# A change to a kernel

A Trainium2 kernel in raw Bass. Each change is traced through the code before it is run; then its result is given, and at the end why.

## The kernel

This version passes the check below.

~~~python
from contextlib import ExitStack
import concourse.bass as bass
from concourse import mybir
F32 = mybir.dt.float32
BF16 = mybir.dt.bfloat16
I32 = mybir.dt.int32
U8 = mybir.dt.uint8
ALU = mybir.AluOpType
ACT = mybir.ActivationFunctionType
AX_X = mybir.AxisListType.X
P = 128
MASKED = -1e30
ALL_MASKED = -5e29
RSQRT_MAGIC = 0x5F3759DF
EPS = 1e-5
TOP_K = 2
ROW_BUFS = 4
SOFT_BUFS = 3
def dims(x, ctx, w_gate, wi_0):
    B, S, D = x.shape
    E, M = w_gate.shape[1], wi_0.shape[2]
    tokens = B * S
    return dict(
        B=B, S=S, D=D, H=ctx.shape[2], E=E, M=M, tokens=tokens, KT=S // P, NT=tokens // P,
        DC=D // P, MC=M // P, ROW=D + E,
        TILES=(TOP_K * tokens + E * (P - 1)) // P,
    )
def gated_attention_moe(nc, x, ctx_in, mask_st, mask_bt, g_attn, g_ffn, wq, bq, wk, bk,
                        w_gate, wi_0, wi_1, wo, out, rows):
    n = dims(x, ctx_in, w_gate, wi_0)
    B, S, D, H, E, M = (n[k] for k in ("B", "S", "D", "H", "E", "M"))
    tokens, KT, NT, DC, MC, ROW, TILES = (n[k] for k in ("tokens", "KT", "NT", "DC", "MC", "ROW", "TILES"))
    scale = float(H) ** -0.5
    PAIRS = TOP_K * NT
    LOOPS = (TILES - 3) // ROW_BUFS
    assert H == P and D == 512 and M == 256 and 1 + LOOPS * ROW_BUFS + 2 == TILES
    with ExitStack() as ctx:
        def sb(name, shape, dt=F32):
            return ctx.enter_context(nc.sbuf_tensor(name, shape, dt))
        def sem(name):
            return ctx.enter_context(nc.semaphore(name))
        bank = [ctx.enter_context(nc.psum_tensor(f"bank{i}", [P, 512], F32)) for i in range(8)]
        ident = sb("ident", [P, P])
        ident_h = sb("ident_h", [P, P], BF16)
        batch_sel = sb("batch_sel", [B, B, P], BF16)
        below = sb("below", [P, P], BF16)
        ones = sb("ones", [P, P], BF16)
        lane_row = sb("lane_row", [P, P])
        tile_row = sb("tile_row", [P, TILES])
        tile_from1 = sb("tile_from1", [P, TILES])
        pair_first = sb("pair_first", [P, TOP_K, NT])
        lane = sb("lane", [P, 1])
        expert_m = sb("expert_m", [P, E])
        step_row = sb("step_row", [P, NT])
        zero_rows = sb("zero_rows", [P, ROW])
        wqk = sb("wqk", [P, 2, P])
        wqkT = sb("wqkT", [P, 2, P])
        bqk = sb("bqk", [P, 2])
        gates = sb("gates", [P, 2])
        tgates = sb("tgates", [P, 2])
        wg_sb = sb("wg_sb", [P, DC, E])
        wgc = sb("wgc", [P, DC, E])
        mean_of = sb("mean_of", [P, P])
        wi_sb = sb("wi_sb", [P, E, DC, 2 * M])
        wo_sb = sb("wo_sb", [P, E, MC, D])
        m8 = sb("m8", [P, KT, S], U8)
        kp8 = sb("kp8", [B, S], U8)
        mask_s = sb("mask_s", [P, KT, S], BF16)
        mask_b = sb("mask_b", [B, S], BF16)
        x_sb = sb("x_sb", [P, B, KT, S])
        c_sb = sb("c_sb", [P, B, KT, P])
        cT = sb("cT", [P, S])
        qkT = sb("qkT", [P, 2, 2, S])
        prob = sb("prob", [P, SOFT_BUFS, KT, S])
        x1T = sb("x1T", [P, 2, DC, P])
        stats = sb("stats", [P, 8, 6])
        mv = sb("mv", [P, 2, NT, 2])
        veps = sb("veps", [P, 2, NT])
        guess = sb("guess", [P, 2, NT])
        tmp = sb("tmp", [P, 2, NT])
        rstd = sb("rstd", [P, 2, NT])
        shift = sb("shift", [P, NT])
        smax = sb("smax", [P, NT])
        esc = sb("esc", [P, NT])
        ebi = sb("ebi", [P, NT])
        esum = sb("esum", [P, NT])
        live = sb("live", [P, NT])
        coef = sb("coef", [P, NT])
        logit = sb("logit", [P, NT, E])
        cand = sb("cand", [P, NT, E])
        eq = sb("eq", [P, NT, E])
        best = sb("best", [P, 2, NT])
        which = sb("which", [P, NT])
        gap = sb("gap", [P, NT])
        tgap = sb("tgap", [P, NT])
        table_trial = sb("table_trial", [P, 1])
        share = sb("share", [P, 2, NT])
        wparts = sb("wparts", [P, 2, NT, E])
        wtok = sb("wtok", [P, NT, E])
        chose = sb("chose", [P, TOP_K, NT, E])
        chosen = sb("chosen", [P, E, NT], BF16)
        total = sb("total", [P, E, NT])
        incl = sb("incl", [P, E * NT])
        count = sb("count", [P, E])
        cmp_c = sb("cmp_c", [P, E, NT])
        ntile = sb("ntile", [P, E])
        tend = sb("tend", [P, E])
        adj = sb("adj", [P, E])
        before = sb("before", [P, E])
        place = sb("place", [P, E, NT])
        old_c = c_sb[:, :, :, :].rearrange("p b k h -> p (b k h)")
        pick = old_c[:, 0:PAIRS * E].rearrange("p (c i e) -> p c i e", c=TOP_K, e=E)
        pos = sb("pos", [P, PAIRS])
        pos_i = sb("pos_i", [P, PAIRS], I32)
        hi_i = sb("hi_i", [P, PAIRS], I32)
        hi = sb("hi", [P, PAIRS])
        lo = sb("lo", [P, PAIRS])
        row_free = sb("row_free", [P, TILES])
        slot_row = sb("slot_row", [P, TILES], I32)
        cmp_t = old_c[:, PAIRS * E:PAIRS * E + TILES * E].rearrange("p (t e) -> p t e", e=E)
        eid = sb("eid", [P, TILES])
        eid_i = sb("eid_i", [P, TILES], I32)
        is_exp = old_c[:, (PAIRS + TILES) * E:(PAIRS + 2 * TILES) * E].rearrange("p (t e) -> p t e", e=E)
        gidx = sb("gidx", [P, ROW_BUFS], I32)
        sidx = sb("sidx", [P, 2], I32)
        old_prob = prob[:, :, :, :].rearrange("p a k d -> p (a k d)")
        xg_end = ROW_BUFS * ROW
        xg = old_prob[:, 0:xg_end].rearrange("p (q n) -> p q n", q=ROW_BUFS)
        def reuse(start, width):
            return old_prob[:, xg_end + start:xg_end + start + 2 * width].rearrange("p (a n) -> p a n", a=2)
        at_lane = old_prob[:, KT * S:KT * S + PAIRS * P // 2].bitcast(BF16).rearrange("p (c l) -> p c l", l=P)
        old_x = x_sb[:, 0].rearrange("p k d -> p (k d)")
        at_tile = old_x[:, 0:PAIRS * TILES // 2].bitcast(BF16).rearrange("p (c t) -> p c t", t=TILES)
        tile_val = x_sb[:, 1].rearrange("p k d -> p (k d)")[:, 0:PAIRS * TILES].bitcast(BF16)\
            .rearrange("p (a c t) -> p a c t", a=2, t=TILES)
        xgT = reuse(0, D)
        y_sb = reuse(2 * D, D)
        gate = reuse(4 * D, M)
        inter = reuse(4 * D + 2 * M, M)
        interT = reuse(4 * D + 4 * M, M)
        wdump = sb("wdump", [P, 2, E])
        wslot = sb("wslot", [P, 2])
        ps_score, ps_mask = bank[0:2], bank[2:4]
        ps_cT, ps_q, ps_k = bank[4], bank[5], bank[4]
        ps_xT = bank[6]
        ps_logit = bank[7]
        ps_within, ps_total, ps_slot = bank[0], bank[1], bank[4]
        ps_h, ps_gT, ps_iT, ps_y = bank[0:2], bank[2:4], bank[4:6], bank[6:8]
        s_wqk = sem("wqk_loaded")
        s_b = sem("biases_loaded")
        s_wg = sem("router_weights_loaded")
        s_gl = sem("gates_loaded")
        s_m8 = sem("mask_loaded")
        s_kp = sem("padding_mask_loaded")
        s_x = [sem(f"x_loaded_{i}") for i in range(B + 1)]
        s_c = [sem(f"ctx_loaded_{b}") for b in range(B)]
        s_big = sem("expert_weights_loaded")
        s_const = sem("constants_made")
        s_bconst = sem("routing_constants_made")
        s_pool = sem("pool_step")
        s_tg = sem("gates_squashed")
        s_ms = sem("mask_addends_made")
        s_mb = sem("padding_addends_made")
        s_wT = sem("wqk_transposed")
        s_wTc = sem("wqk_copied")
        s_cT = sem("ctx_transposed")
        s_cTc = sem("ctx_copied")
        s_q = sem("q_projected")
        s_k = sem("k_projected")
        s_qc = sem("q_biased")
        s_kc = sem("k_biased")
        s_sc = sem("scores_and_mask_made")
        s_t1 = sem("scores_taken")
        s_t2 = sem("mask_taken")
        s_dve = sem("dve_step")
        s_aff = sem("exp_operands_ready")
        s_e = sem("exp_done")
        s_coef = sem("coefficients_ready")
        s_x1 = sem("x1_done_by_vector")
        s_x1p = sem("x1_done_by_pool")
        s_gs = sem("rsqrt_guessed")
        s_sh = sem("norm_operands_ready")
        s_cm = sem("router_means_made")
        s_wgc = sem("router_weights_centred")
        s_shv = sem("last_norm_operands_ready")
        s_xn = sem("xn_done")
        s_xT = sem("x1_transposed")
        s_xTc = sem("x1T_copied")
        s_lg = sem("logits_made")
        s_best = sem("top2_found")
        s_gap = sem("gap_ready")
        s_tgap = sem("gap_squashed")
        s_wt = sem("token_weights_ready")
        s_x1st = [sem(f"x1_stored_{b}") for b in range(B)]
        s_xnst = [sem(f"xn_stored_{b}") for b in range(B)]
        s_wst = sem("token_weights_stored")
        s_zst = sem("padding_stored")
        s_ch = sem("chosen_ready")
        s_rank = sem("ranks_made")
        s_lo = sem("slots_ready")
        s_at = sem("pair_tiles_placed")
        s_ln = sem("pair_lanes_placed")
        s_lane = sem("slot_lanes_ready")
        s_oh = sem("lane_onehots_ready")
        s_sl = sem("pair_summed")
        s_slot = sem("slot_rows_ready")
        s_eid = sem("tile_experts_ready")
        s_g = [sem(f"rows_gathered_{i}") for i in range(ROW_BUFS)]
        s_gT = sem("rows_transposed")
        s_gTc = sem("rowsT_copied")
        s_h = sem("hidden_made")
        s_gate = sem("gate_done")
        s_ws = sem("slot_weight_ready")
        s_in = sem("inter_done")
        s_iT = sem("inter_transposed")
        s_iTc = sem("interT_copied")
        s_y = sem("y_made")
        s_yc = sem("y_copied")
        s_sct = sem("y_scattered")
        s_gi = sem("gather_index_ready")
        s_si = sem("scatter_index_ready")
        s_pass = sem("waits_passed")
        block = ctx.enter_context(nc.Block())
        out_v = out[0:tokens, :].rearrange("(b k p) d -> b p k d", b=B, p=P)
        xn_v = rows[0:tokens, 0:D].rearrange("(b k p) d -> b p k d", b=B, p=P)
        wt_v = rows[0:tokens, D:ROW].rearrange("(i p) e -> p i e", p=P)
        LAG = KT + 2
        NORM_GROUPS = [(KT * b, KT * (b + 1)) for b in range(B - 1)] + [(NT - KT, NT - 2)]
        def await_x1(eng, b, k):
            if k == KT - 1:
                eng.wait_ge(s_x1p, b + 1)
            else:
                eng.wait_ge(s_x1, (KT - 1) * b + k + 1)
        def tiles(t, b):
            return t[:, b * KT:(b + 1) * KT]
        @block.sync
        def _(sp):
            half = KT // 2
            x0 = x[0].rearrange("(k p) d -> p k d", p=P)
            sp.dma_start(wqk[:, 0, :], wq).then_inc(s_wqk, 16)
            for b in range(B):
                sp.dma_start(c_sb[:, b], ctx_in[b].rearrange("(k p) h -> p k h", p=P)).then_inc(s_c[b], 16)
                if b == 0:
                    for i in range(2):
                        sp.dma_start(x_sb[:, 0, i * half:(i + 1) * half], x0[:, i * half:(i + 1) * half, :])\
                          .then_inc(s_x[i], 16)
                    sp.dma_start(m8[:, :, :], mask_st.rearrange("(k p) t -> p k t", p=P)).then_inc(s_m8, 16)
                else:
                    sp.dma_start(x_sb[:, b], x[b].rearrange("(k p) d -> p k d", p=P)).then_inc(s_x[b + 1], 16)
            for e in range(E):
                sp.dma_start(wi_sb[:, e, :, 0:M], wi_0[e].rearrange("(c p) m -> p c m", p=P)).then_inc(s_big, 16)
                sp.dma_start(wi_sb[:, e, :, M:2 * M], wi_1[e].rearrange("(c p) m -> p c m", p=P)).then_inc(s_big, 16)
                sp.dma_start(wo_sb[:, e, :, :], wo[e].rearrange("(c p) d -> p c d", p=P)).then_inc(s_big, 16)
            for b in range(B):
                await_x1(sp, b, KT - 2)
                await_x1(sp, b, KT - 1)
                sp.dma_start(out_v[b], x_sb[:, b]).then_inc(s_x1st[b], 16)
                sp.wait_ge(s_xn, KT * (b + 1))
                sp.dma_start(xn_v[b], prob[:, b % SOFT_BUFS]).then_inc(s_xnst[b], 16)
        @block.gpsimd
        def _(pool):
            step = [0]
            def link(ins):
                step[0] += 1
                ins.then_inc(s_pool, 1)
                pool.wait_ge(s_pool, step[0])
            def eye(t, pattern, fill=1.0, compare=ALU.not_equal):
                return pool.affine_select(out=t, in_=t, compare_op=compare, fill=fill, base=0, pattern=pattern,
                                          channel_multiplier=-1)
            pool.memset(batch_sel[:, :, :], 0.0)
            pool.memset(ident_h[:, :], 0.0)
            link(pool.memset(ident[:, :], 0.0))
            eye(ident[:, :], [[1, P]]).then_inc(s_const, 1)
            pool.memset(mean_of[:, :], 1.0 / D)
            eye(ident_h[:, :], [[1, P]])
            eye(batch_sel[:, :, :], [[1, B], [0, P]]).then_inc(s_const, 1)
            pool.dma_start(kp8[:, :], mask_bt).then_inc(s_kp, 16)
            pool.dma_start(gates[:, 0:1], g_attn.partition_broadcast(P)).then_inc(s_gl, 16)
            pool.dma_start(gates[:, 1:2], g_ffn.partition_broadcast(P)).then_inc(s_gl, 16)
            pool.iota(expert_m[:, :], [[1, E]], base=-E, channel_multiplier=0, allow_small_or_imprecise_dtypes=True)
            link(pool.memset(below[:, :], -1.0))
            pool.affine_select(out=below[:, :], in_=below[:, :], compare_op=ALU.is_ge, fill=0.0, base=0, pattern=[[-1, P]],
                               channel_multiplier=1)
            pool.memset(ones[:, :], 1.0)
            for t, pattern, base, mult in (
                (lane_row, [[1, P]], 0, 0), (tile_row, [[1, TILES]], 0, 0), (tile_from1, [[1, TILES]], 1, 0),
                (step_row, [[P, NT]], 0, 0), (pair_first, [[0, TOP_K], [P, NT]], -tokens, 0),
                (lane, [[0, 1]], 0, 1),
            ):
                pool.iota(t[:], pattern, base=base, channel_multiplier=mult, allow_small_or_imprecise_dtypes=True)
            link(pool.memset(zero_rows[:, :], 0.0))
            pool.dma_start(rows[tokens:tokens + P, :], zero_rows[:, :]).then_inc(s_zst, 16)
            pool.dma_start(out[tokens:tokens + P, :], zero_rows[:, 0:D]).then_inc(s_zst, 16)
            pool.memset(pos_i[:, :], 0).then_inc(s_bconst, 1)
            def newton(g):
                a, z = NORM_GROUPS[g]
                pool.wait_ge(s_gs, g + 1)
                v, y, t = veps[:, 1, a:z], guess[:, 1, a:z], tmp[:, 1, a:z]
                for n in range(3):
                    link(pool.tensor_tensor(t, y, y, ALU.mult))
                    link(pool.tensor_tensor(t, t, v, ALU.mult))
                    link(pool.tensor_scalar(t, t, -0.5, 1.5, ALU.mult, ALU.add))
                    link(pool.tensor_tensor(rstd[:, 1, a:z] if n == 2 else y, t, y, ALU.mult))
                link(pool.tensor_tensor(t, mv[:, 1, a:z, 0], rstd[:, 1, a:z], ALU.mult))
                pool.tensor_scalar(shift[:, a:z], t, -1.0, None, ALU.mult).then_inc(s_sh, 1)
            def residual(b):
                p, xs = prob[:, b % SOFT_BUFS, KT - 1, :], x_sb[:, b, KT - 1, :]
                pool.wait_ge(s_coef, b + 1)
                link(pool.tensor_scalar(p, p, coef[:, KT * (b + 1) - 1:KT * (b + 1)], None, ALU.mult))
                pool.tensor_tensor(xs, p, xs, ALU.add).then_inc(s_x1p, 1)
            residual(0)
            for b in range(1, B - 1):
                newton(b - 1)
                residual(b)
            residual(B - 1)
            newton(B - 2)
            newton(B - 1)
            full = [P, NT, E]
            pool.wait_ge(s_best, 1)
            pool.tensor_tensor(gap[:, :], best[:, 0, :], best[:, 1, :], ALU.subtract).then_inc(s_gap, 1)
            pool.wait_ge(s_tgap, 1)
            for c, sign in enumerate((0.5, -0.5)):
                link(pool.tensor_scalar(share[:, c, :], tgap[:, :], sign, 0.5, ALU.mult, ALU.add))
                link(pool.tensor_scalar(share[:, c, :], share[:, c, :], tgates[:, 1:2], None, ALU.mult))
                link(pool.tensor_tensor(wparts[:, c], chose[:, c], share[:, c, :].unsqueeze(2).to_broadcast(full),
                                        ALU.mult))
            pool.tensor_tensor(wtok[:, :, :], wparts[:, 0], wparts[:, 1], ALU.add).then_inc(s_wt, 1)
            pt = [P, PAIRS, TILES]
            pool.wait_ge(s_lo, 1)
            pool.wait_ge(s_x1st[1], 16)
            pool.wait_ge(s_xn, 2 * KT)
            pool.tensor_tensor(tile_val[:, 0], at_tile[:, :, :],
                               pair_first[:, :, :].rearrange("p c i -> p (c i)").unsqueeze(2).to_broadcast(pt),
                               ALU.mult).then_inc(s_at, 1)
            pool.wait_ge(s_slot, 1)
            pool.wait_ge(s_zst, 32)
            pool.wait_ge(s_wst, 16)
            for b in range(B):
                pool.wait_ge(s_xnst[b], 16)
                pool.wait_ge(s_x1st[b], 16)
            def waited():
                pool.sem_inc(s_pass, 1)
            def gather(kk, r):
                q = r % ROW_BUFS
                pool.tensor_copy(gidx[:, q:q + 1], slot_row[:, bass.ds(ROW_BUFS * kk + r, 1)]).then_inc(s_gi, 1)
                pool.wait_ge(s_gi, ROW_BUFS * kk + r + 1)
                waited()
                pool.indirect_dma_start(xg[:, q, :], None, rows,
                                        bass.IndirectOffsetOnAxis(ap=gidx[:, q:q + 1], axis=0)).then_inc(s_g[q], 16)
            def scatter(kk, r):
                q = r % 2
                pool.tensor_copy(sidx[:, q:q + 1], slot_row[:, bass.ds(ROW_BUFS * kk + r, 1)]).then_inc(s_si, 1)
                pool.wait_ge(s_si, ROW_BUFS * kk + r + 1)
                pool.wait_ge(s_yc, ROW_BUFS * kk + r + 1)
                waited()
                pool.indirect_dma_start(out, bass.IndirectOffsetOnAxis(ap=sidx[:, q:q + 1], axis=0), y_sb[:, q, :],
                                        None, compute_op=ALU.add).then_inc(s_sct, 16)
                pool.wait_ge(s_sct, 16 * (ROW_BUFS * kk + r + 1))
            for r in range(ROW_BUFS):
                gather(0, r)
            turns = (TILES - ROW_BUFS) // ROW_BUFS
            with pool.Fori(0, turns) as kk:
                for r in range(ROW_BUFS):
                    scatter(kk, r)
                    gather(kk, r + ROW_BUFS)
            for j in range(turns * ROW_BUFS, TILES):
                scatter(0, j)
                if j + ROW_BUFS < TILES:
                    gather(0, j + ROW_BUFS)
        @block.scalar
        def _(act):
            act.dma_start(wqk[:, 1, :], wk).then_inc(s_wqk, 16)
            act.dma_start(bqk[:, 0:1], bq.rearrange("(o a) -> o a", a=1)).then_inc(s_b, 16)
            act.dma_start(bqk[:, 1:2], bk.rearrange("(o a) -> o a", a=1)).then_inc(s_b, 16)
            act.dma_start(wg_sb[:, :, :], w_gate.rearrange("(c p) e -> p c e", p=P)).then_inc(s_wg, 16)
            def project_out(b):
                act.wait_ge(s_cT, b + 1)
                if b >= 1:
                    act.wait_ge(s_k, b)
                act.activation(cT[:, :], ps_cT[:, :], ACT.Copy).then_inc(s_cTc, 1)
                if b == 0:
                    act.wait_ge(s_kp, 16)
                    act.activation(mask_b[:, :], kp8[:, :], ACT.Copy, scale=MASKED).then_inc(s_mb, 1)
                    act.wait_ge(s_m8, 16)
                    for k in range(KT):
                        act.activation(mask_s[:, k, :], m8[:, k, :], ACT.Copy, scale=MASKED).then_inc(s_ms, 1)
                    act.wait_ge(s_b, 32)
                if b >= 2:
                    act.wait_ge(s_sc, KT * (b - 1))
                act.wait_ge(s_q, b + 1)
                act.activation(qkT[:, b % 2, 0, :], ps_q[:, :], ACT.Identity, bias=bqk[:, 0:1]).then_inc(s_qc, 1)
                act.wait_ge(s_k, b + 1)
                act.activation(qkT[:, b % 2, 1, :], ps_k[:, :], ACT.Identity, bias=bqk[:, 1:2]).then_inc(s_kc, 1)
            def exp(b, k):
                i = KT * b + k
                act.wait_ge(s_aff, i + 1)
                act.activation(prob[:, b % SOFT_BUFS, k, :], prob[:, b % SOFT_BUFS, k, :], ACT.Exp, scale=esc[:, i:i + 1],
                               bias=ebi[:, i:i + 1], accum_out=esum[:, i:i + 1]).then_inc(s_e, 1)
            def norm(i):
                b, k = i // KT, i % KT
                if i == NT - 2:
                    act.wait_ge(s_shv, 1)
                elif k == 0:
                    act.wait_ge(s_sh, b + 1)
                act.activation(prob[:, b % SOFT_BUFS, k, :], x_sb[:, b, k, :], ACT.Identity,
                               scale=rstd[:, 1, i:i + 1], bias=shift[:, i:i + 1]).then_inc(s_xn, 1)
            def turned(i):
                act.wait_ge(s_xT, i + 1)
                if i >= 2:
                    act.wait_ge(s_lg, i - 1)
                act.activation(x1T[:, i % 2].rearrange("p c t -> p (c t)"), ps_xT[:, :], ACT.Copy).then_inc(s_xTc, 1)
            act.wait_ge(s_wT, 1)
            act.activation(wqkT[:, :, :].rearrange("p a o -> p (a o)"), ps_xT[:, 0:2 * P], ACT.Copy).then_inc(s_wTc, 1)
            project_out(0)
            act.wait_ge(s_gl, 32)
            act.activation(tgates[:, :], gates[:, :], ACT.Tanh).then_inc(s_tg, 1)
            for b in range(B):
                if b + 1 < B:
                    project_out(b + 1)
                for k in range(KT):
                    i = KT * b + k
                    exp(b, k)
                    if i >= LAG:
                        turned(i - LAG)
                    if b >= 2 and 1 <= k <= KT // 2:
                        for q in range(2):
                            norm(KT * (b - 2) + 2 * (k - 1) + q)
            for i in range(NT - LAG, NT - KT):
                turned(i)
            for i in range(KT):
                norm(NT - 2 * KT + i)
                turned(NT - KT + i)
            for i in range(NT - KT, NT):
                norm(i)
            act.wait_ge(s_gap, 1)
            act.activation(tgap[:, :], gap[:, :], ACT.Tanh, scale=0.5).then_inc(s_tgap, 1)
            act.wait_ge(s_tgap, 1)
            act.activation(table_trial[:, :], tgap[:, 0:1], ACT.Silu)
            act.wait_ge(s_lo, 1)
            act.wait_ge(s_x1st[1], 16)
            act.wait_ge(s_lg, NT)
            act.activation(tile_val[:, 1], at_tile[:, :, :], ACT.Copy, scale=lane[:, 0:1]).then_inc(s_ln, 1)
            act.wait_ge(s_wt, 1)
            act.dma_start(wt_v, wtok[:, :, :]).then_inc(s_wst, 16)
            def rows_out(kk, r):
                j = ROW_BUFS * kk + r
                act.wait_ge(s_gT, j + 1)
                if r >= 2:
                    act.wait_ge(s_h, j - 1)
                act.activation(xgT[:, r % 2, :], ps_gT[r % 2][:, :], ACT.Copy).then_inc(s_gTc, 1)
            def silu(kk, r):
                j = ROW_BUFS * kk + r
                act.wait_ge(s_h, j + 1)
                if r >= 2:
                    act.wait_ge(s_in, j - 1)
                act.activation(gate[:, r % 2, :], ps_h[r % 2][:, 0:M], ACT.Silu).then_inc(s_gate, 1)
            rows_out(0, 0)
            rows_out(0, 1)
            silu(0, 0)
            silu(0, 1)
            with act.Fori(0, LOOPS) as kk:
                for r in range(2, 2 + ROW_BUFS):
                    rows_out(kk, r)
                    silu(kk, r)
            rows_out(0, TILES - 1)
            silu(0, TILES - 1)
        @block.tensor
        def _(pe):
            pe.wait_ge(s_wqk, 32)
            pe.wait_ge(s_const, 1)
            for i in range(2):
                last = pe.transpose(ps_xT[:, i * P:(i + 1) * P], wqk[:, i, :], ident[:, :])
            last.then_inc(s_wT, 1)
            def project(b):
                pe.wait_ge(s_c[b], 16)
                if b >= 1:
                    pe.wait_ge(s_kc, b)
                for k in range(KT):
                    last = pe.transpose(ps_cT[:, k * P:(k + 1) * P], c_sb[:, b, k, :], ident[:, :])
                last.then_inc(s_cT, 1)
                pe.wait_ge(s_cTc, b + 1)
                if b == 0:
                    pe.wait_ge(s_wTc, 1)
                if b >= 1:
                    pe.wait_ge(s_qc, b)
                pe.matmul(ps_q[:, :], wqkT[:, 0, :], cT[:, :], start=True, stop=True).then_inc(s_q, 1)
                pe.matmul(ps_k[:, :], wqkT[:, 1, :], cT[:, :], start=True, stop=True).then_inc(s_k, 1)
            def score(i):
                b, k = i // KT, i % KT
                if k == 0:
                    pe.wait_ge(s_qc, b + 1)
                    pe.wait_ge(s_kc, b + 1)
                if i >= 2:
                    pe.wait_ge(s_t1, i - 1)
                pe.matmul(ps_score[i % 2][:, :], qkT[:, b % 2, 0, k * P:(k + 1) * P], qkT[:, b % 2, 1, :],
                          start=True, stop=True)
                if i == 0:
                    pe.wait_ge(s_const, 2)
                    pe.wait_ge(s_mb, 1)
                if i < KT:
                    pe.wait_ge(s_ms, i + 1)
                if i >= 2:
                    pe.wait_ge(s_t2, i - 1)
                pe.matmul(ps_mask[i % 2][:, :], ident_h[:, :], mask_s[:, k, :], start=True, stop=False)
                pe.matmul(ps_mask[i % 2][:, :], batch_sel[:, b, :], mask_b[:, :], start=False, stop=True)\
                  .then_inc(s_sc, 1)
            def turn(i):
                b, k = i // KT, i % KT
                await_x1(pe, b, k)
                if i >= 1:
                    pe.wait_ge(s_xTc, i)
                else:
                    pe.wait_ge(s_wTc, 1)
                for c in range(DC):
                    last = pe.transpose(ps_xT[:, c * P:(c + 1) * P], x_sb[:, b, k, c * P:(c + 1) * P], ident[:, :])
                last.then_inc(s_xT, 1)
            def route(i):
                pe.wait_ge(s_xTc, i + 1)
                if i == 0:
                    pe.wait_ge(s_wgc, 1)
                for c in range(DC):
                    last = pe.matmul(ps_logit[:, i * E:(i + 1) * E], x1T[:, i % 2, c, :], wgc[:, c, :],
                                     start=(c == 0), stop=(c == DC - 1))
                last.then_inc(s_lg, 1)
            project(0)
            score(0)
            score(1)
            pe.wait_ge(s_wg, 16)
            pe.wait_ge(s_const, 2)
            for c in range(DC):
                last = pe.matmul(ps_logit[:, 0:E], mean_of[:, :], wg_sb[:, c, :], start=(c == 0), stop=(c == DC - 1))
            last.then_inc(s_cm, 1)
            for b in range(B):
                if b + 1 < B:
                    project(b + 1)
                for k in range(KT):
                    i = KT * b + k
                    if i + 2 < NT:
                        score(i + 2)
                    if i >= LAG:
                        turn(i - LAG)
                    if i > LAG:
                        route(i - LAG - 1)
            for i in range(NT - LAG, NT):
                turn(i)
                route(i - 1)
            route(NT - 1)
            pe.wait_ge(s_bconst, 1)
            pe.wait_ge(s_ch, 1)
            ch = chosen[:, :, :].rearrange("p e i -> p (e i)")
            pe.matmul(ps_total[:, 0:E * NT], ones[:, :], ch, start=True, stop=True)
            pe.matmul(ps_within[:, 0:E * NT], below[:, :], ch, start=True, stop=True).then_inc(s_rank, 1)
            pe.wait_ge(s_at, 1)
            pe.wait_ge(s_ln, 1)
            for j in range(PAIRS):
                if j % 8 == 0:
                    pe.wait_ge(s_oh, j // 8 + 1)
                for a in range(2):
                    last = pe.matmul(ps_slot[:, 0:TILES], at_lane[:, j, :], tile_val[:, a, j, :],
                                     start=(j + a == 0), stop=(j + a == PAIRS))
            last.then_inc(s_sl, 1)
            def rows_turn(kk, r):
                j = ROW_BUFS * kk + r
                pe.wait_ge(s_g[r % ROW_BUFS], 16 * (kk + r // ROW_BUFS + 1))
                if r >= 2:
                    pe.wait_ge(s_gTc, j - 1)
                for c in range(DC):
                    last = pe.transpose(ps_gT[r % 2][:, c * P:(c + 1) * P],
                                        xg[:, r % ROW_BUFS, c * P:(c + 1) * P], ident[:, :])
                last.then_inc(s_gT, 1)
            def expert(kk, r):
                return pe.value_load(eid_i[0:1, bass.ds(ROW_BUFS * kk + r, 1)], min_val=0, max_val=E - 1)
            def hidden(kk, r, e):
                j = ROW_BUFS * kk + r
                pe.wait_ge(s_gTc, j + 1)
                if r >= 2:
                    pe.wait_ge(s_in, j - 1)
                for c in range(DC):
                    last = pe.matmul(ps_h[r % 2][:, :], xgT[:, r % 2, c * P:(c + 1) * P],
                                     wi_sb[:, bass.ds(e, 1), c, :], start=(c == 0), stop=(c == DC - 1))
                last.then_inc(s_h, 1)
            def inter_turn(kk, r):
                j = ROW_BUFS * kk + r
                pe.wait_ge(s_in, j + 1)
                if r >= 2:
                    pe.wait_ge(s_iTc, j - 1)
                for c in range(MC):
                    last = pe.transpose(ps_iT[r % 2][:, c * P:(c + 1) * P], inter[:, r % 2, c * P:(c + 1) * P],
                                        ident[:, :])
                last.then_inc(s_iT, 1)
            def down(kk, r, e):
                j = ROW_BUFS * kk + r
                pe.wait_ge(s_iTc, j + 1)
                if r >= 2:
                    pe.wait_ge(s_yc, j - 1)
                for c in range(MC):
                    last = pe.matmul(ps_y[r % 2][:, :], interT[:, r % 2, c * P:(c + 1) * P],
                                     wo_sb[:, bass.ds(e, 1), c, :], start=(c == 0), stop=(c == MC - 1))
                last.then_inc(s_y, 1)
            for i in range(9):
                pe.matmul(ps_gT[0][:, :], ident_h[:, :], mask_s[:, 0, :], start=True, stop=True)
            pe.wait_ge(s_big, 16 * 3 * E)
            pe.wait_ge(s_eid, 1)
            rows_turn(0, 0)
            rows_turn(0, 1)
            hidden(0, 0, expert(0, 0))
            hidden(0, 1, expert(0, 1))
            inter_turn(0, 0)
            rows_turn(0, 2)
            down(0, 0, expert(0, 0))
            inter_turn(0, 1)
            def step_tile(kk, r, last=False):
                hidden(kk, r, expert(kk, r))
                if not last:
                    rows_turn(kk, r + 1)
                down(kk, r - 1, expert(kk, r - 1))
                inter_turn(kk, r)
            with pe.Fori(0, LOOPS) as kk:
                for r in range(2, 2 + ROW_BUFS):
                    step_tile(kk, r)
            step_tile(0, TILES - 1, last=True)
            down(0, TILES - 1, expert(0, TILES - 1))
        @block.vector
        def _(dve):
            steps = [0]
            def link(ins):
                steps[0] += 1
                ins.then_inc(s_dve, 1)
                dve.wait_ge(s_dve, steps[0])
            def bcast(ap, shape):
                return ap.to_broadcast(shape)
            def statistics(norm, i):
                link(dve.bn_stats(stats[:, i % 8, :], x_sb[:, i // KT, i % KT, :]))
                return dve.bn_aggr(mv[:, norm, i, :], stats[:, i % 8, :])
            def guessed(norm, a, z):
                v, y = veps[:, norm, a:z], guess[:, norm, a:z]
                link(dve.tensor_scalar(v, mv[:, norm, a:z, 1], EPS, None, ALU.add))
                link(dve.tensor_scalar(y.bitcast(I32), v.bitcast(I32), 1, None, ALU.arith_shift_right))
                return dve.tensor_scalar(y.bitcast(I32), y.bitcast(I32), -1.0, float(RSQRT_MAGIC), ALU.mult, ALU.add)
            def newton(norm, a, z):
                v, y, t = veps[:, norm, a:z], guess[:, norm, a:z], tmp[:, norm, a:z]
                for n in range(3):
                    link(dve.tensor_tensor(t, y, y, ALU.mult))
                    link(dve.scalar_tensor_tensor(out=t, in0=t, scalar=-0.5, in1=v, op0=ALU.mult, op1=ALU.mult))
                    link(dve.scalar_tensor_tensor(out=rstd[:, norm, a:z] if n == 2 else y, in0=t, scalar=1.5, in1=y,
                                                  op0=ALU.add, op1=ALU.mult))
            def first_rstd(a, z):
                link(guessed(0, a, z))
                newton(0, a, z)
                link(dve.tensor_scalar(esc[:, a:z], rstd[:, 0, a:z], scale, None, ALU.mult))
            def first_stats(i):
                b, k = i // KT, i % KT
                if b > 0 and k == 0:
                    dve.wait_ge(s_x[b + 1], 16)
                elif b == 0 and k % (KT // 2) == 0:
                    dve.wait_ge(s_x[k // (KT // 2)], 16)
                return statistics(0, i)
            def attend(b, k):
                i = KT * b + k
                dve.wait_ge(s_sc, i + 1)
                s = prob[:, b % SOFT_BUFS, k, :]
                if b >= SOFT_BUFS and k == 0:
                    dve.wait_ge(s_xnst[b - SOFT_BUFS], 16)
                dve.scalar_tensor_tensor(out=s, in0=x_sb[:, b, k, :], scalar=mv[:, 0, i, 0:1],
                                         in1=ps_score[i % 2][:, :], op0=ALU.subtract,
                                         op1=ALU.mult).then_inc(s_t1, 1)
                dve.wait_ge(s_t1, i + 1)
                dve.tensor_tensor_reduce(s, s, ps_mask[i % 2][:, :], 1.0, -3e38, ALU.add, ALU.max,
                                         smax[:, i:i + 1]).then_inc(s_t2, 1)
                dve.wait_ge(s_t2, i + 1)
                dve.scalar_tensor_tensor(out=ebi[:, i:i + 1], in0=smax[:, i:i + 1], scalar=-1.0,
                                         in1=esc[:, i:i + 1], op0=ALU.mult, op1=ALU.mult).then_inc(s_aff, 1)
            def coefficients(b):
                lv, cf = tiles(live, b), tiles(coef, b)
                link(dve.tensor_scalar(lv, tiles(smax, b), ALL_MASKED, None, ALU.is_gt))
                dve.wait_ge(s_e, KT * (b + 1))
                link(dve.tensor_tensor(cf, tiles(esum, b), lv, ALU.mult))
                link(dve.reciprocal(cf, cf))
                if b == 0:
                    dve.wait_ge(s_tg, 1)
                dve.scalar_tensor_tensor(out=cf, in0=cf, scalar=tgates[:, 0:1], in1=lv, op0=ALU.mult,
                                         op1=ALU.mult).then_inc(s_coef, 1)
                dve.wait_ge(s_coef, b + 1)
            def residual(b, k):
                i = KT * b + k
                if k < KT - 1:
                    dve.scalar_tensor_tensor(out=x_sb[:, b, k, :], in0=prob[:, b % SOFT_BUFS, k, :],
                                             scalar=coef[:, i:i + 1], in1=x_sb[:, b, k, :], op0=ALU.mult,
                                             op1=ALU.add).then_inc(s_x1, 1)
                await_x1(dve, b, k)
                return statistics(1, i)
            for i in range(KT):
                last = first_stats(i)
            link(last)
            first_rstd(0, KT)
            for k in range(KT):
                attend(0, k)
                for i in range(KT + (B - 1) * k, KT + (B - 1) * (k + 1)):
                    last = first_stats(i)
            link(last)
            first_rstd(KT, NT)
            dve.wait_ge(s_cm, 1)
            dve.tensor_tensor(wgc[:, :, :], wg_sb[:, :, :], bcast(ps_logit[:, 0:E].unsqueeze(1), [P, DC, E]),
                              ALU.subtract).then_inc(s_wgc, 1)
            for b in range(1, B):
                if b == SOFT_BUFS:
                    coefficients(b - 1)
                    residual(b - 1, 0)
                for k in range(KT):
                    attend(b, k)
                    if b < SOFT_BUFS and k == 0:
                        coefficients(b - 1)
                    elif b < SOFT_BUFS:
                        residual(b - 1, k - 1)
                    elif k < KT - 2:
                        residual(b - 1, k + 1)
                link(residual(b - 1, KT - 1))
                guessed(1, KT * (b - 1), KT * b).then_inc(s_gs, 1)
            coefficients(B - 1)
            residual(B - 1, 0)
            link(residual(B - 1, 1))
            guessed(1, NT - KT, NT - 2).then_inc(s_gs, 1)
            residual(B - 1, 2)
            link(residual(B - 1, 3))
            link(guessed(1, NT - 2, NT))
            newton(1, NT - 2, NT)
            dve.scalar_tensor_tensor(out=shift[:, NT - 2:NT], in0=mv[:, 1, NT - 2:NT, 0], scalar=-1.0,
                                     in1=rstd[:, 1, NT - 2:NT], op0=ALU.mult, op1=ALU.mult).then_inc(s_shv, 1)
            dve.wait_ge(s_bconst, 1)
            dve.wait_ge(s_lg, NT)
            dve.wait_ge(s_sh, len(NORM_GROUPS))
            dve.wait_ge(s_shv, 1)
            full = [P, NT, E]
            link(dve.tensor_tensor(logit[:, :, :], ps_logit[:, 0:NT * E].rearrange("p (i e) -> p i e", e=E),
                                   bcast(rstd[:, 1, :].unsqueeze(2), full), ALU.mult))
            em = bcast(expert_m[:, :].unsqueeze(1), full)
            for c in range(TOP_K):
                one = chose[:, c]
                link(dve.tensor_reduce(best[:, c, :], logit[:, :, :], AX_X, ALU.max))
                link(dve.tensor_tensor(eq[:, :, :], logit[:, :, :], bcast(best[:, c, :].unsqueeze(2), full),
                                       ALU.is_equal))
                link(dve.tensor_tensor(cand[:, :, :], eq[:, :, :], em, ALU.mult))
                link(dve.tensor_reduce(which[:, :], cand[:, :, :], AX_X, ALU.min))
                ins = dve.tensor_tensor(one, em, bcast(which[:, :].unsqueeze(2), full), ALU.is_equal)
                if c == 0:
                    link(ins)
                    link(dve.scalar_tensor_tensor(out=logit[:, :, :], in0=one, scalar=-1e38, in1=logit[:, :, :],
                                                  op0=ALU.mult, op1=ALU.add))
                else:
                    ins.then_inc(s_best, 1)
                    dve.wait_ge(s_best, 1)
            dve.tensor_tensor(chosen[:, :, :], chose[:, 0].rearrange("p i e -> p e i"),
                              chose[:, 1].rearrange("p i e -> p e i"), ALU.add).then_inc(s_ch, 1)
            dve.wait_ge(s_rank, 1)
            flat = lambda t: t[:, :, :].rearrange("p e i -> p (e i)")
            en = [P, E, NT]
            link(dve.tensor_copy(flat(total), ps_total[:, 0:E * NT]))
            link(dve.tensor_tensor_scan(incl[:, :], flat(total), flat(total), 0.0, ALU.add, ALU.bypass))
            link(dve.tensor_reduce(count[:, :], total[:, :, :], AX_X, ALU.add))
            last_incl = incl[:, :].rearrange("p (e i) -> p e i", e=E)[:, :, NT - 1]
            dve.scalar_tensor_tensor(out=before[:, :], in0=count[:, :], scalar=float(P), in1=last_incl,
                                     op0=ALU.add, op1=ALU.subtract)
            dve.tensor_tensor(flat(place), incl[:, :], ps_within[:, 0:E * NT], ALU.add)
            link(dve.tensor_tensor(cmp_c[:, :, :], bcast(count[:, :].unsqueeze(2), en),
                                   bcast(step_row[:, :].unsqueeze(1), en), ALU.is_gt))
            link(dve.tensor_reduce(ntile[:, :], cmp_c[:, :, :], AX_X, ALU.add))
            dve.scalar_tensor_tensor(out=adj[:, :], in0=ntile[:, :], scalar=-float(P), in1=before[:, :],
                                     op0=ALU.mult, op1=ALU.add)
            link(dve.tensor_tensor_scan(tend[:, :], ntile[:, :], ntile[:, :], 0.0, ALU.add, ALU.bypass))
            link(dve.scalar_tensor_tensor(out=adj[:, :], in0=tend[:, :], scalar=float(P), in1=adj[:, :],
                                          op0=ALU.mult, op1=ALU.add))
            link(dve.tensor_tensor(place[:, :, :], place[:, :, :], bcast(adj[:, :].unsqueeze(2), en), ALU.add))
            for c in range(TOP_K):
                ins = dve.tensor_tensor(pick[:, c], chose[:, c], place[:, :, :].rearrange("p e i -> p i e"), ALU.mult)
            link(ins)
            link(dve.tensor_reduce(pos[:, :], pick[:, :, :, :].rearrange("p c i e -> p (c i) e"), AX_X, ALU.add))
            link(dve.tensor_copy(pos_i[:, :], pos[:, :]))
            link(dve.tensor_scalar(hi_i[:, :], pos_i[:, :], 7, None, ALU.arith_shift_right))
            link(dve.tensor_copy(hi[:, :], hi_i[:, :]))
            dve.scalar_tensor_tensor(out=lo[:, :], in0=hi[:, :], scalar=-float(P), in1=pos[:, :],
                                     op0=ALU.mult, op1=ALU.add).then_inc(s_lane, 1)
            pt, pl = [P, PAIRS, TILES], [P, 8, P]
            dve.wait_ge(s_x1st[0], 16)
            dve.wait_ge(s_xn, KT)
            dve.tensor_tensor(at_tile[:, :, :], bcast(tile_from1[:, :].unsqueeze(1), pt),
                              bcast(hi[:, :].unsqueeze(2), pt), ALU.is_equal).then_inc(s_lo, 1)
            dve.wait_ge(s_lane, 1)
            dve.wait_ge(s_xnst[1], 16)
            for a in range(0, PAIRS, 8):
                dve.tensor_tensor(at_lane[:, a:a + 8, :], bcast(lane_row[:, :].unsqueeze(1), pl),
                                  bcast(lo[:, a:a + 8].unsqueeze(2), pl), ALU.is_equal).then_inc(s_oh, 1)
            te = [P, TILES, E]
            link(dve.tensor_tensor(cmp_t[:, :, :], bcast(tile_row[:, :].unsqueeze(2), te),
                                   bcast(tend[:, :].unsqueeze(1), te), ALU.is_ge))
            link(dve.tensor_reduce(eid[:, :], cmp_t[:, :, :], AX_X, ALU.add))
            link(dve.tensor_scalar(eid[:, :], eid[:, :], float(E - 1), None, ALU.min))
            dve.wait_ge(s_sl, 1)
            link(dve.tensor_scalar(row_free[:, :], ps_slot[:, 0:TILES], 0.0, lane[:, 0:1], ALU.is_equal, ALU.mult))
            dve.scalar_tensor_tensor(out=slot_row[:, :], in0=ps_slot[:, 0:TILES], scalar=float(tokens),
                                     in1=row_free[:, :], op0=ALU.add, op1=ALU.add).then_inc(s_slot, 1)
            dve.tensor_copy(eid_i[:, :], eid[:, :]).then_inc(s_eid, 1)
            link(dve.tensor_scalar(eid[:, :], eid[:, :], -float(E), None, ALU.add))
            link(dve.tensor_tensor(is_exp[:, :, :], bcast(expert_m[:, :].unsqueeze(1), te),
                                   bcast(eid[:, :].unsqueeze(2), te), ALU.is_equal))
            def slot_weight(kk, r):
                j = ROW_BUFS * kk + r
                q = r % ROW_BUFS
                dve.wait_ge(s_g[q], 16 * (kk + r // ROW_BUFS + 1))
                dve.scalar_tensor_tensor(out=wdump[:, r % 2, :], in0=xg[:, q, D:ROW], scalar=1.0,
                                         in1=is_exp[:, bass.ds(j, 1), :].rearrange("p a e -> p (a e)"),
                                         op0=ALU.mult, op1=ALU.mult,
                                         accum_out=wslot[:, r % 2:r % 2 + 1]).then_inc(s_ws, 1)
            def combine(kk, r):
                j = ROW_BUFS * kk + r
                dve.wait_ge(s_ws, j + 1)
                dve.wait_ge(s_gate, j + 1)
                if r >= 2:
                    dve.wait_ge(s_iT, j - 1)
                dve.scalar_tensor_tensor(out=inter[:, r % 2, :], in0=gate[:, r % 2, :], scalar=wslot[:, r % 2:r % 2 + 1],
                                         in1=ps_h[r % 2][:, M:2 * M], op0=ALU.mult, op1=ALU.mult).then_inc(s_in, 1)
            def inter_out(kk, r):
                j = ROW_BUFS * kk + r
                dve.wait_ge(s_iT, j + 1)
                if r >= 2:
                    dve.wait_ge(s_y, j - 1)
                dve.tensor_copy(interT[:, r % 2, :], ps_iT[r % 2][:, 0:M]).then_inc(s_iTc, 1)
            def y_out(kk, r):
                j = ROW_BUFS * kk + r
                dve.wait_ge(s_y, j + 1)
                if r >= 2:
                    dve.wait_ge(s_sct, 16 * (j - 1))
                dve.tensor_copy(y_sb[:, r % 2, :], ps_y[r % 2][:, :]).then_inc(s_yc, 1)
            slot_weight(0, 0)
            combine(0, 0)
            inter_out(0, 0)
            def step_tile(kk, r):
                slot_weight(kk, r)
                combine(kk, r)
                y_out(kk, r - 1)
                inter_out(kk, r)
            step_tile(0, 1)
            with dve.Fori(0, LOOPS) as kk:
                for r in range(2, 2 + ROW_BUFS):
                    step_tile(kk, r)
            step_tile(0, TILES - 1)
            y_out(0, TILES - 1)
_INS = ['x', 'ctx_512', 'mask_SxS2_bk1', 'mask_BxS2_bf0', 'g_xattn', 'g_ffn', 'L0_xattn_Wq', 'L0_xattn_bq',
        'L0_xattn_Wk', 'L0_xattn_bk', 'L0_ffn_w_gate', 'L0_ffn_wi_0', 'L0_ffn_wi_1', 'L0_ffn_wo']
def kernel(**inputs):
    import numpy as _np
    import concourse.bacc as _bacc
    from concourse import mybir as _mybir
    from concourse.bass_utils import run_bass_kernel_spmd as _run
    nc = _bacc.Bacc("TRN2", target_bir_lowering=False, num_devices=1)
    arrays, args = {}, []
    for name in _INS:
        a = _np.ascontiguousarray(inputs[name])
        arrays[f"in_{name}_dram"] = a
        args.append(nc.dram_tensor(f"in_{name}_dram", a.shape, _mybir.dt.from_np(a.dtype), kind="ExternalInput").ap())
    B, S, D = inputs['x'].shape
    E = inputs['L0_ffn_w_gate'].shape[1]
    out = nc.dram_tensor("out_0_dram", (B * S + P, D), F32, kind="ExternalOutput").ap()
    rows = nc.dram_tensor("normed_rows", (B * S + P, D + E), F32, kind="Internal").ap()
    gated_attention_moe(nc, *args, out, rows)
    r = _run(nc, [arrays], core_ids=[0])
    return r.results[0]["out_0_dram"][:B * S].reshape(B, S, D)
~~~

## The check

Each version is built for the chip and then run in the instruction-level simulator with its race detector on. The run must end, and the outputs must be finite and agree with the reference within bounds. A version can fail by a data race, a semaphore race, a deadlock, NaN or inf, wrong values, a read of memory that it has not written, or a refusal by the build. The simulator fills memory that was never written with NaN and refuses most reads of bytes that still belong to an earlier tile. The race detector takes semaphore waits and drains, with what follows from them, as order. Queue order serves between TensorE's matmuls and transposes, except in the row-tile case below; on another engine it does not order a compute instruction's write after an earlier compute instruction's read, whatever the distance. It also counts as data races, when nothing orders them, two engines on one PSUM bank and 32-partition quadrant, reads included; two matmuls from different row tiles of one tiling mode into one bank and quadrant; and two Pool instructions in which different Q7 cores both read or both write the same 16 partitions, the cores being counted from each operand's start partition. A wait on an engine's compute instruction covers its earlier compute instructions. Most reads of SBUF or PSUM bytes last written under another tensor's name are refused, padding included.

## Change 1, to the kernel above

~~~diff
--- before.py
+++ after.py
@@ -45,9 +45,9 @@
         batch_sel = sb("batch_sel", [B, B, P], BF16)
         below = sb("below", [P, P], BF16)
         ones = sb("ones", [P, P], BF16)
-        lane_row = sb("lane_row", [P, P])
+        lane_row = sb("lane_row", [P, P], BF16)
         tile_row = sb("tile_row", [P, TILES])
-        tile_from1 = sb("tile_from1", [P, TILES])
+        tile_from1 = sb("tile_from1", [P, TILES], BF16)
         pair_first = sb("pair_first", [P, TOP_K, NT])
         lane = sb("lane", [P, 1])
         expert_m = sb("expert_m", [P, E])
@@ -88,7 +88,6 @@
         coef = sb("coef", [P, NT])
         logit = sb("logit", [P, NT, E])
         cand = sb("cand", [P, NT, E])
-        eq = sb("eq", [P, NT, E])
         best = sb("best", [P, 2, NT])
         which = sb("which", [P, NT])
         gap = sb("gap", [P, NT])
@@ -113,8 +112,8 @@
         pos = sb("pos", [P, PAIRS])
         pos_i = sb("pos_i", [P, PAIRS], I32)
         hi_i = sb("hi_i", [P, PAIRS], I32)
-        hi = sb("hi", [P, PAIRS])
-        lo = sb("lo", [P, PAIRS])
+        hi = sb("hi", [P, PAIRS], BF16)
+        lo = sb("lo", [P, PAIRS], BF16)
         row_free = sb("row_free", [P, TILES])
         slot_row = sb("slot_row", [P, TILES], I32)
         cmp_t = old_c[:, PAIRS * E:PAIRS * E + TILES * E].rearrange("p (t e) -> p t e", e=E)
@@ -316,7 +315,7 @@
             newton(B - 2)
             newton(B - 1)
             full = [P, NT, E]
-            pool.wait_ge(s_best, 1)
+            pool.wait_ge(s_best, 2)
             pool.tensor_tensor(gap[:, :], best[:, 0, :], best[:, 1, :], ALU.subtract).then_inc(s_gap, 1)
             pool.wait_ge(s_tgap, 1)
             for c, sign in enumerate((0.5, -0.5)):
@@ -422,14 +421,15 @@
                     exp(b, k)
                     if i >= LAG:
                         turned(i - LAG)
-                    if b >= 2 and 1 <= k <= KT // 2:
+                    early = b == B - 1
+                    if b >= 2 and (k < KT // 2 if early else 1 <= k <= KT // 2):
                         for q in range(2):
-                            norm(KT * (b - 2) + 2 * (k - 1) + q)
+                            norm(KT * (b - 2) + 2 * (k if early else k - 1) + q)
             for i in range(NT - LAG, NT - KT):
                 turned(i)
             for i in range(KT):
+                turned(NT - KT + i)
                 norm(NT - 2 * KT + i)
-                turned(NT - KT + i)
             for i in range(NT - KT, NT):
                 norm(i)
             act.wait_ge(s_gap, 1)
@@ -726,29 +726,34 @@
             newton(1, NT - 2, NT)
             dve.scalar_tensor_tensor(out=shift[:, NT - 2:NT], in0=mv[:, 1, NT - 2:NT, 0], scalar=-1.0,
                                      in1=rstd[:, 1, NT - 2:NT], op0=ALU.mult, op1=ALU.mult).then_inc(s_shv, 1)
+            def top2(a, z):
+                full = [P, z - a, E]
+                em = bcast(expert_m[:, :].unsqueeze(1), full)
+                lg, ca = logit[:, a:z, :], cand[:, a:z, :]
+                link(dve.tensor_tensor(lg, ps_logit[:, a * E:z * E].rearrange("p (i e) -> p i e", e=E),
+                                       bcast(rstd[:, 1, a:z].unsqueeze(2), full), ALU.mult))
+                for c in range(TOP_K):
+                    one = chose[:, c, a:z, :]
+                    link(dve.tensor_reduce(best[:, c, a:z], lg, AX_X, ALU.max))
+                    link(dve.tensor_tensor(ca, lg, bcast(best[:, c, a:z].unsqueeze(2), full), ALU.is_equal))
+                    link(dve.tensor_tensor(ca, ca, em, ALU.mult))
+                    link(dve.tensor_reduce(which[:, a:z], ca, AX_X, ALU.min))
+                    ins = dve.tensor_tensor(one, em, bcast(which[:, a:z].unsqueeze(2), full), ALU.is_equal)
+                    if c == 0:
+                        link(ins)
+                        link(dve.scalar_tensor_tensor(out=lg, in0=one, scalar=-1e38, in1=lg, op0=ALU.mult,
+                                                      op1=ALU.add))
+                    else:
+                        ins.then_inc(s_best, 1)
             dve.wait_ge(s_bconst, 1)
+            dve.wait_ge(s_sh, B - 1)
+            dve.wait_ge(s_lg, NT - KT)
+            top2(0, NT - KT)
+            dve.wait_ge(s_sh, B)
+            dve.wait_ge(s_shv, 1)
             dve.wait_ge(s_lg, NT)
-            dve.wait_ge(s_sh, len(NORM_GROUPS))
-            dve.wait_ge(s_shv, 1)
-            full = [P, NT, E]
-            link(dve.tensor_tensor(logit[:, :, :], ps_logit[:, 0:NT * E].rearrange("p (i e) -> p i e", e=E),
-                                   bcast(rstd[:, 1, :].unsqueeze(2), full), ALU.mult))
-            em = bcast(expert_m[:, :].unsqueeze(1), full)
-            for c in range(TOP_K):
-                one = chose[:, c]
-                link(dve.tensor_reduce(best[:, c, :], logit[:, :, :], AX_X, ALU.max))
-                link(dve.tensor_tensor(eq[:, :, :], logit[:, :, :], bcast(best[:, c, :].unsqueeze(2), full),
-                                       ALU.is_equal))
-                link(dve.tensor_tensor(cand[:, :, :], eq[:, :, :], em, ALU.mult))
-                link(dve.tensor_reduce(which[:, :], cand[:, :, :], AX_X, ALU.min))
-                ins = dve.tensor_tensor(one, em, bcast(which[:, :].unsqueeze(2), full), ALU.is_equal)
-                if c == 0:
-                    link(ins)
-                    link(dve.scalar_tensor_tensor(out=logit[:, :, :], in0=one, scalar=-1e38, in1=logit[:, :, :],
-                                                  op0=ALU.mult, op1=ALU.add))
-                else:
-                    ins.then_inc(s_best, 1)
-                    dve.wait_ge(s_best, 1)
+            top2(NT - KT, NT)
+            dve.wait_ge(s_best, 2)
             dve.tensor_tensor(chosen[:, :, :], chose[:, 0].rearrange("p i e -> p e i"),
                               chose[:, 1].rearrange("p i e -> p e i"), ALU.add).then_inc(s_ch, 1)
             dve.wait_ge(s_rank, 1)
~~~

### Trace

1. The diff, hunk by hunk.
- `lane_row`, `tile_from1`: F32 to BF16; written by Pool `iota`, read by DVE `is_equal`.
- `eq` removed.
- `hi`, `lo`: F32 to BF16; written and read on DVE.
- Pool: `wait_ge(s_best, 1)` becomes 2, in front of the `gap` subtraction.
- ACT main loop: for `b == B - 1` the `norm` calls move from k = 1, 2 to k = 0, 1; touches `prob`, `s_sh`, `s_xn`.
- ACT tail: `turned(NT - KT + i)` now precedes `norm(NT - 2 * KT + i)`; touches `x1T`, `ps_xT` (bank 6), `s_xT`, `s_lg`, `s_xTc`.
- DVE: the top-2 search becomes `top2(a, z)`, called for tiles 0 to NT-KT behind `s_lg >= NT - KT`, and for the rest behind `s_lg >= NT`; reads `ps_logit` (bank 7), `rstd`; writes `logit`, `cand`, `best`, `which`, `chose`; `s_best` counts to 2.

2. Sizes. `ps_score[i % 2][:, :]` is 512 wide and multiplies `x_sb[:, b, k, :]` of width S, so S = 512 and KT = 4, LAG = 6. B and E come from inputs and are not printed. `LOOPS = (TILES - 3) // 4` with the assert asks TILES ≡ 3 mod 4; B = 4, E = 8 gives tokens 2048, NT = 16, TILES = (4096 + 1016) // 128 = 39, which fits. These numbers are used below; `len(NORM_GROUPS)` = B = 4, matching the new `wait_ge(s_sh, B)`.

3. BF16 values. `lane_row` holds 0..127, `tile_from1` 1..39, `hi` = `pos >> 7` at most about 40, `lo` = `pos - 128 * hi` in 0..127. BF16 holds integers up to 256 exactly. The `lo` instruction reads `hi` (BF16) and `pos` (F32) and computes in fp32, so `-128 * hi + pos` is exact before rounding. All outputs lie in SBUF, so no narrow PSUM write arises. The `iota` call carries `allow_small_or_imprecise_dtypes=True` for every tensor in its loop. No value changes.

4. `eq` removed. `ca` is now written by `is_equal`, then multiplied in place; each of those is wrapped in `link`, which waits on `s_dve` for its completion. `cand` is written before its first read in each slice. For c = 1 the write of `ca` follows the linked `tensor_reduce(which...)` that read it. Closed by the links.

5. `s_best`. Each `top2` increments once, both from DVE. Pool waits for 2, DVE waits for 2 before building `chosen`. No wait at 1 remains. The unlinked last instruction of the first call writes `chose[:, 1, 0:12]` and reads `which[:, 0:12]`; the second call touches slices 12:16 only, and its first `link` covers the earlier instruction in any case. No fault here.

6. Early `norm` on ACT, b = 3. k = 0 issues `norm(4)`, `norm(5)`; k = 1 issues `norm(6)`, `norm(7)`. The order of `s_xn` increments stays 0..15. `norm(4)` waits `s_sh >= 2`, from Pool's `newton(1)`, which waits `s_gs >= 2`, raised by DVE at the end of its b = 2 trip. Does that chain need anything ACT issues later? DVE's b = 2 trip needs `s_e >= 8` and `residual(1)` on Pool, both earlier. Pool reaches `newton(1)` after `newton(0)`, `residual(1)`, and ahead of `residual(2)`. ACT reaches `norm(4)` after `exp(3, 0)`, which needs `attend(3, 0)`, later on DVE than that `s_gs` increment. No cycle. The write to `prob[:, 1]` follows DVE's and Pool's `residual(1, ·)` reads through `s_gs` then `s_sh`, so it is ordered.

7. Swapped ACT tail. Order now: `turned(10)`, `turned(11)`, `turned(12)`, `norm(8)`, `turned(13)`, `norm(9)`, `turned(14)`, `norm(10)`, `turned(15)`, `norm(11)`. `turned(12)` waits `s_xT >= 13`: PE `turn(12)` waits `s_x1 >= 10`, DVE `residual(3, 0)`, behind `coefficients(3)` and `s_e >= 16`; all exps are already issued. DVE's `attend(3, 0)` needed `s_xnst[0]`, from `norm(0..3)` in b = 2, unchanged. `norm(8)` waits `s_sh >= 3`: Pool `residual(3)`, then `newton(2)` on `s_gs >= 3`. None of these waits on a later ACT instruction. No deadlock.

8. Waits before the first `top2`. `s_sh >= 3` covers `rstd[:, 1, 0:12]`, written by Pool `newton(0..2)`. Pool's `newton(3)` writes `rstd[:, 1, 12:14]`, other bytes. `s_lg >= 12` covers `route(0..11)`, which wrote `ps_logit[:, 0:96]`. The data read is complete.

9. Bank 7 during the first `top2`. Its first instruction is `dve.tensor_tensor(lg, ps_logit[:, a * E:z * E]..., ...)`, a DVE read of bank 7, columns 0:96, all 128 partitions. `route(12..15)` write `ps_logit[:, 96:128]`, the same bank, all four quadrants. The old code waited `s_lg >= NT` before its only read of the logits; that wait now stands after the first call. Question: are `route(12..15)` ordered before or after this read by another chain?

10. Before the read? PE's tail is `turn(12)`, `route(11)`, `turn(13)`, `route(12)`, `turn(14)`, `route(13)`, `turn(15)`, `route(14)`, `route(15)`. DVE's waits ahead of the read: `s_bconst` (Pool), `s_sh >= 3` (Pool, following from `s_gs` and `s_coef`), `s_lg >= 12`, its own `s_dve` links and its own `s_t1`, `s_t2`, `s_coef` and `s_x1`, `s_x1p >= 4` (Pool), `s_e >= 16` (ACT `exp(3, 3)`, which precedes `turned(9)`, so it knows at most `s_lg >= 7`), `s_sc >= 16` (`score(15)`, issued at i = 13, ahead of `route(6)`), and, earlier, `s_cm` (PE, ahead of `route(0)`), `s_xnst[0]` (SP, behind `norm(3)`), `s_tg` (ACT) and the `s_x` loads. The latest PE instruction known finished is `route(11)`. `route(12..15)` are not ordered before.

11. After the read? `route(i)` waits only `s_xTc >= i + 1`. `turned(15)` waits `s_xT >= 16` and `s_lg >= 14`; `turn(15)` waits `s_x1p >= 4` and `s_xTc >= 15`. ACT's waits up to `turned(15)` add `s_sh >= 3`; `s_shv` comes only at `norm(14)`, later, and is raised before `top2` anyway. The read increments `s_dve` only, on which DVE alone waits. PE's first wait on a DVE increment raised after the read, `s_ch`, comes after `route(15)`. Nothing places these matmuls after the read.

12. Consequence. The Trainium skill, "PSUM — Partial Sum Buffer", states that two engines on one bank and quadrant collide even at disjoint columns, and that guards go by bank, not by address. The check counts this pairing as a data race, judged by order from waits. Four TensorE write groups to bank 7 are unordered with one DVE read of it. The `start=True` of each group clears written-bits only, not data, so the values in 0:96 would stay intact in the simulator; the fault is the conflict.

13. Second `top2`. `s_sh >= 4`, `s_shv >= 1` and `s_lg >= 16` precede its read of columns 96:128 and `rstd[:, 1, 12:16]`. The next PE write to bank 7 is `ps_y[1]` in `down`, far behind `s_ch`. Ordered.

14. Weighing. Steps 3 to 8 and 13 close. A builder refusal of a BF16 operand remains a small possibility that no printed line supports. The missing order of steps 10 and 11 holds on every schedule. The forecast is a data race on PSUM bank 7 between the first `top2` read and `route(12..15)`.

Verdict before the run: it fails with a data race (chance of passing: 4 in 100).

### Result

The version failed with a data race.

~~~text
PsumBankConflict: PSUM bank conflict (core 0): DVE READ(bank7) and the earlier PE WRITE(bank7) both use PSUM bank 7, partitions 0-31, and nothing orders them: the earlier instruction is PE instruction #186 and engine DVE is only synchronized with PE instructions through #178.
Prior Instruction I-1025 :  PE Matmult out=[dt.float32@bank7_set+96:[[512, 128], [1, 8]]] in=[dt.float32@wgc_set+24:[[32, 128], [1, 8]], dt.float32@x1T_set+384:[[1024, 128], [1, 128]]] start_tensor_calc=False stop_tensor_calc=True tile_size=(128, 128) tile_position=(0, 0)  update:S[logits_made]++1
Current Instruction I-2071 : DVE TensorTensor wait:S[logits_made]>=12 out=[dt.float32@logit_set:[[128, 128], [1, 96]]] in=[dt.float32@bank7_set:[[512, 128], [1, 96]], dt.float32@rstd_set+16:[[32, 128], [1, 12], [0, 8]]] op=AluOpType.mult  update:S[dve_step]++1
~~~

## Trying a fix

Steps 9 to 12 found this fault. PE #186, writing `bank7_set+96`, is the last matmul of `route(12)`; the wait `logits_made>=12` reaches only #178, the end of `route(11)`. The DVE read of columns 0:96 needs a bank that `route(12..15)` leave alone: bank 5, idle then.

~~~diff
--- before.py
+++ after.py
@@ -143,5 +143,5 @@
         ps_cT, ps_q, ps_k = bank[4], bank[5], bank[4]
         ps_xT = bank[6]
-        ps_logit = bank[7]
+        ps_logit, ps_logit_end = bank[7], bank[5]
         ps_within, ps_total, ps_slot = bank[0], bank[1], bank[4]
         ps_h, ps_gT, ps_iT, ps_y = bank[0:2], bank[2:4], bank[4:6], bank[6:8]
@@ -519,6 +519,7 @@
                 if i == 0:
                     pe.wait_ge(s_wgc, 1)
+                ps = ps_logit if i < NT - KT else ps_logit_end
                 for c in range(DC):
-                    last = pe.matmul(ps_logit[:, i * E:(i + 1) * E], x1T[:, i % 2, c, :], wgc[:, c, :],
+                    last = pe.matmul(ps[:, i * E:(i + 1) * E], x1T[:, i % 2, c, :], wgc[:, c, :],
                                      start=(c == 0), stop=(c == DC - 1))
                 last.then_inc(s_lg, 1)
@@ -731,5 +732,6 @@
                 em = bcast(expert_m[:, :].unsqueeze(1), full)
                 lg, ca = logit[:, a:z, :], cand[:, a:z, :]
-                link(dve.tensor_tensor(lg, ps_logit[:, a * E:z * E].rearrange("p (i e) -> p i e", e=E),
+                ps = ps_logit if a < NT - KT else ps_logit_end
+                link(dve.tensor_tensor(lg, ps[:, a * E:z * E].rearrange("p (i e) -> p i e", e=E),
                                        bcast(rstd[:, 1, a:z].unsqueeze(2), full), ALU.mult))
                 for c in range(TOP_K):
~~~

`route(12..15)` now write bank 5. ACT's last read of `ps_q` there precedes them, because `score(12)` waits `s_qc >= 4`. The second `top2` reads bank 5 behind `s_lg >= 16`, and its next writer, `inter_turn(0, 1)`, follows `s_ch`. The first `top2` has bank 7 to itself until `down`. No count or space total changes. What remains is a fault past the stopping point, such as a refused BF16 operand, which looks small. Chance of passing: 91 in 100.

The patched version passed the check.

The patch cures the fault: with `route(12..15)` in bank 5 the check passes, and no wait was added, so the first `top2` still starts on `s_lg >= 12`. The sentence before the patch, "The DVE read of columns 0:96 needs a bank that `route(12..15)` leave alone: bank 5, idle then", is false in that bank 5 is not where that read goes, since it stays on bank 7; the four write groups and the second `top2` read move. The patched version was not run on a chip.

## Why change 1 failed

The check and the Trainium skill, "PSUM — Partial Sum Buffer", decide it: two engines on one bank and quadrant collide even at disjoint columns. Before the change, `dve.wait_ge(s_lg, NT)` stood before the only such read of the logits. By that page a chip would be harmed whenever the accesses overlap: `PSUM_COLLISION`, status 1004, and mostly wrong data for the reader (not run).

The trace in hindsight. The forecast was right, and steps 9 to 12 decided it. The message names `route(12)`, the first of the four groups they left unordered.

The count in step 10 holds: `exp(3, 3)` "knows at most `s_lg >= 7`". `turned(8)` waits `s_lg >= 7`, and its wait `s_xT >= 9` reaches `turn(8)`, issued after `route(6)`, the same 7. `exp(3, 3)` also waits `s_aff >= 16`, which follows `score(15)`, issued after `route(5)`; that gives 6.

Step 2 guessed B = 4 and E = 8; the printed 12, 96 and 8 confirm them. The doubt over BF16 operands is settled: the build accepted them, and the patched version keeps them and passes.

To carry over. When a PSUM read is split so that part of it starts on a lower semaphore count, check whether the remaining matmuls write the same bank and quadrant with nothing ordering them before or after that read; disjoint columns do not separate the two engines.
